# A change to a kernel

A Trainium2 kernel in raw Bass. Each change is traced through the code before it is run; then its result is given, and at the end why.

## The inputs

From the reference program:

~~~python
kernel_name = 'mk_prb_d1_jaxref_r8_8b0793'
~~~

The reference program's inputs, by name, type and shape:

~~~text
L0_attn_x: float32 [8, 512, 128]
L0_attn_Wq_down: float32 [128, 1024]
L0_attn_Wk_down: float32 [128, 1024]
L0_attn_Wv_down: float32 [128, 1024]
L0_attn_Wq_up_c: float32 [64, 4]
L0_attn_Wq_up_e: float32 [64, 4]
L0_attn_Wk_up_c: float32 [64, 4]
L0_attn_Wk_up_e: float32 [64, 4]
L0_attn_Wv_up: float32 [64, 8]
L0_attn_Wc: float32 [128, 128]
L0_ffn_Wqkv: float32 [6, 128, 3072]
L0_ffn_q_scale: float32 [6, 64]
L0_ffn_k_scale: float32 [6, 64]
L0_ffn_Wo: float32 [6, 1024, 128]
L0_ffn_ln_g: float32 [6, 128]
L0_ffn_ln_b: float32 [6, 128]
L0_ffn_W1: float32 [6, 128, 682]
L0_ffn_b1: float32 [6, 682]
L0_ffn_W2: float32 [6, 341, 128]
L0_ffn_b2: float32 [6, 128]
~~~

## The kernel

This version passes the check below. Parts that the changes do not touch are left out, as marked.

~~~python
import math
from contextlib import ExitStack
import numpy as np
import concourse.bass as bass
from concourse import mybir
F32, F32R, BF16 = mybir.dt.float32, mybir.dt.float32r, mybir.dt.bfloat16
ACT = mybir.ActivationFunctionType
ALU = mybir.AluOpType
AX = mybir.AxisListType
P = 128
B, T, C = 8, 512, 128
TT = T // P
NTOK = B * T
HEADS, DA, LAT = 16, 8, 64
DEPTH, D, WIN = 6, 64, 32
# ... lines 16 to 23 left out
def shape_constants():
# ... lines 25 to 27 left out
    t = np.arange(T, dtype=f32)
    freqs = (t[:, None] * inv_freq[None, :]).astype(f32)
    freqs = np.concatenate([freqs, freqs], -1)
    base = ((half + f32(0.4 * D)) / f32(1.4 * D)).astype(f32)
    power = ((t - T // 2) / (WIN // 2)).astype(f32)
    scale = (base[None, :] ** power[:, None]).astype(f32)
# ... lines 34 to 40 left out
    rot = rot.reshape(TT, P, 2, 2, D).transpose(1, 0, 2, 3, 4).astype(f32)
# ... lines 42 to 45 left out
    ca = np.concatenate([np.ones((T, 4), f32), np.cos(fr)], -1)
    sa = np.concatenate([np.zeros((T, 4), f32), np.sin(fr) * s4], -1)
    ca, sa = np.tile(ca, (1, HEADS)).T, np.tile(sa, (1, HEADS)).T
    qs = f32(1.0 / math.sqrt(DA))
    crot = np.stack([ca * qs, sa * qs, ca, sa], 1).astype(f32)
    row, key = np.arange(P), np.arange(2 * WIN)
    q = row % WIN
    ok = (key[None] >= q[:, None]) & (key[None] <= q[:, None] + WIN)
    first = ok & (key[None] >= WIN)
# ... lines 55 to 66 left out
def build(nc, ins, out, layers=DEPTH):
    ctx = ExitStack()
    with ctx:
# ... lines 70 to 73 left out
        scratch = nc.dram_tensor("x_plus_causal", [B, TT, P, C], F32, kind="Internal").ap()
        xd = ins["x"].rearrange("b (t p) c -> b p t c", p=P)
        qk_rows = nc.dram_tensor("qk_rows", [2, 2, P, 4, T], F32R, kind="Internal").ap().bitcast(F32)
# ... lines 77 to 79 left out
        xT = sb("xT", [NTOK])
        ident = sb("ident", [P])
        identb = sb("identb", [P], BF16)
        lmask = sb("lmask", [2, HP * 2 * WIN], BF16)
# ... lines 84 to 94 left out
        rot = sb("rot", [TT, 2, 2, D])
        rots = sb("rots", [TT, 2, 2, D])
        qks = sb("qks", [2, 2, D])
        xs = sb("xs", [WIN + T])
        xwin = sb("xwin", [TT, 2, 4, P], F32R)
        p2 = sb("p2", [2, HP, 2, 2 * WIN], F32R)
# ... lines 101 to 104 left out
        at = [0]
# ... lines 106 to 113 left out
        ysb = take(2, 8, HEADS * WIN)
# ... lines 115 to 117 left out
        xw = take(TT, 2, C)
        qbd = take(2, HP, 4, 2, WIN)
        kT = take(HP, WIN + T)
        assert at[0] <= AREA
        at[0] = 0
# ... lines 123 to 126 left out
        ld, lrs = take(B, T), take(B, T)
        at[0] = at_ln
        gg = take(2, 3, 512)
        uu = take(2, 3, 512)
        assert at[0] <= AREA - 4096 - HP * (WIN + T)
        at[0] = 0
        et0, et1, et2 = take(2, 4, T), take(2, 4, T - P), take(2, 4, T - P)
        v32 = take(2, TT * 4 * 2, 2, 32)
        crot = take(4, T)
        ra, rb_ = take(2, T), take(2, T)
        ysum, yraw, yT = take(T), take(T), take(2, T)
# ... lines 138 to 143 left out
        xres = take(2, TT, C)
        assert at[0] <= AREA
        xb = ysum
        wd = area[:, NTOK:NTOK + 3 * HP * P].rearrange("p (a b c) -> p a b c", a=3, b=HP)
        xtok = area[:, 0:NTOK].rearrange("p (n c) -> p n c", c=C)
        lx = xn_all.rearrange("p (b t) -> p b t", t=T)
        final = area[:, AREA - 2 * NTOK:AREA].rearrange("p (s b t c) -> p s b t c", s=2, b=B, t=TT)
        lnm, lnv, lnr = sb("lnm", [NTOK // P]), sb("lnv", [NTOK // P]), sb("lnr", [NTOK // P])
        mlp = p2[:, :, :, :, :].rearrange("p a b c d -> p (a b c d)").rearrange("p (s e t) -> p s e t", s=2, e=2)
        mlp_hi, mlp_lo = mlp[:, 0], mlp[:, 1]
        split_qk = mlp
        stacks = xwin[:, :, :, :, :].rearrange("p a b c d -> p (a b c d)").rearrange("p (s g t) -> p s g t", s=2, g=4)
        qm = xwin[:, :, :, :, :].rearrange("p a b c d -> p (a b c d)").rearrange("p (n x t) -> p n x t", n=4, x=2)
        stack_q = wqk_hi[:, :].rearrange("p (g t) -> p g t", g=4)
        stack_k = wqk_lo[:, :].rearrange("p (g t) -> p g t", g=4)
        mrows = ptT[:, :, 0:2, :]
        xs_hi, xs_lo = xwin[:, :, 0, 0, :], xwin[:, :, 1, 0, :]
        chunks = [stacks[:, i // 4, i % 4, :] for i in range(8)]
        chunks += [ptT[:, i // 2, 4 * (i % 2):4 * (i % 2) + 4, :].rearrange("p a b -> p (a b)") for i in range(4)]
        uu_hi = [chunks[0:3], chunks[3:6]]
        uu_lo = [chunks[6:9], chunks[9:12]]
        spare = sb("spare", [28])
        banks = ctx.enter_context(nc.psum_tensor("bank", [P, 8, 512], F32))
        ps = [banks[:, i, :] for i in range(8)]
        pj, rbank, sbank, tbank, ybank, mbank = ps[0:2], ps[2], ps[3], ps[4], ps[5:7], ps[7]
        S = {n: sem(n) for n in (
            "const", "xload0", "xload1", "xload2", "xload3", "c_weights", "eps_set", "wo_zero", "w_loaded", "w_loaded2", "w1_loaded", "w2_loaded",
            "wcomb_mm", "wcomb_ready",
            "ln0_mean", "ln0_sq", "ln0_rstd", "ln0_x", "xn_tr", "xT_ready", "xs_zero",
            "rows_set", "rows_out0", "rows_out1", "qk_out", "mx_out", "v32_zero", "v32_set", "nmx_zero", "c_proj", "c_half", "c_rope", "c_split",
# ... lines 174 to 180 stand in the diff
            "lx", "lx_zero", "lmean", "ldif", "lsq", "lvar", "lln", "lrs", "xn", "bias", "b1_ready", "mhi", "mlo", "gate", "gelu", "aa",
            "uu", "uh", "ul", "w2_split", "down", "mx",
            "f_in", "f_tr", "f_sum", "f_out",
        )}
        block = ctx.enter_context(nc.Block())
        def pipeline(eng, step):
            for t in range(LAG):
                step(t, 0, 0)
            with eng.Fori(0, B - 2) as i:
                for t in range(LAG, LAG + TT):
                    step(t, i, 1)
            for t in range(LAG, LAG + 2 * TT):
                step(t, B - 2, 2)
        def behind(t, i, part, lag):
            s = t - lag
            if (part == 0 and s < 0) or (part == 2 and s >= 2 * TT):
                return None
            return s % TT, i + s // TT
        SLOTS = B * 4
        FIRST, LAST = -7, 4 * (B - 1) + 9
        def valid(a):
            return 0 <= a < B
        def slot(n):
            return 0 <= n < SLOTS
        by_act = ("v", "perm")
        turn, ordinal, count = {}, {}, {"rows_read": 0, "rows_read_act": 0}
        order = []
# ... lines 208 to 231 left out
        def _(sp):
# ... lines 233 to 288 left out
            for l in range(layers + 1):
# ... lines 290 to 293 left out
                sp.wait_ge(S["w_split"], l * 8)
                sp.wait_ge(S["wvo_mm"], l * 4)
# ... lines 296 to 299 left out
                sp.dma_start(qks[:, :, :, :], ins["qks"][source].unsqueeze(0).to_broadcast([P, 2, 2, D])).then_inc(S["w_loaded"], 16)
                if l == layers:
                    break
                sp.wait_ge(S["mx"], l * B)
# ... lines 304 to 318 left out
        def _(pe):
# ... lines 320 to 326 left out
            for b in range(B):
# ... lines 328 to 337 left out
                for t in range(TT):
                    m = nc.tensor.transpose(ps[b % 4][:, t * P:(t + 1) * P], xtok[:, b * TT + t, :], ident[:, :])
# ... lines 340 to 347 left out
            def project_causal(a, side):
                o = free_banks("rope", a, side)
                for i in range(2):
                    mm(o[:, i, :], wcomb[:, 2 * side + i, :], xT[:, a * T:(a + 1) * T]).then_inc(S["c_proj"], 1)
            def causal_values(a):
                o = free_banks("v", a)
                for t in range(TT):
                    m = mm(o[:, 0, t * P:(t + 1) * P], xT[:, a * T + t * P:a * T + (t + 1) * P], wcomb[:, 4, :])
# ... lines 356 to 364 left out
            def causal_out(a):
                o = free_banks("out", a)
                pe.wait_ge(S["yT_ready"], 2 * a + 2)
                for t in range(TT):
# ... lines 369 to 371 left out
            def rows_of_scores(n, u):
                hg, x, qt = n % 4, u % 2, TT - 1 - u // 2
# ... lines 374 to 385 left out
            def columns_of_scores(n, p):
# ... lines 387 to 393 left out
                for kt, c0 in blocks:
                    for g, rows in ((0, low), (1, high)):
                        m = mm(o[g][:, c0:c0 + T - kt * P], stack_k[rows, hg, kt * P:(kt + 1) * P], qm[rows, n % 4, x, kt * P:T],
                               c0 == 0, True)
                        if kt == blocks[-1][0]:
                            m.then_inc(S["c_s2"], 1)
            def weigh_causal(n):
# ... lines 401 to 405 left out
                for kt in range(TT):
                    pe.wait_ge(S["c_sel"], 4 * n + kt + 1)
                    e, c0 = ((et0, 0), (et1, 0), (et2, 0), (et2, 2 * P))[kt]
                    for r in range(4):
                        m = mm(ps[7][32 * r:32 * r + 32, kt * P:T], v32[:, a % 2, (kt * 4 + r) * 2 + hg // 2, hg % 2, :],
                               e[:, n % 2, r, c0:c0 + T - kt * P], hg % 2 == 0 and kt == 0, hg % 2 == 1 and kt == 3)
# ... lines 412 to 451 left out
            with pe.Fori(0, layers) as l:
# ... lines 453 to 463 left out
                def step(t, i, part):
                    def g_of(bt):
                        return l * B + bt
                    def join_weights():
                        if part or t >= 4:
                            return
                        if t == 0:
                            pe.wait_ge(S["wo_zero"], 1)
                            pe.wait_ge(S["mx"], l * B)
                        pe.wait_ge(S["w_loaded"], (l + 1) * (5 * 16))
                        pe.wait_ge(S["wvo_ready"], 4 * l + t)
# ... lines 475 to 478 left out
                        m.then_inc(S["wvo_mm"], 1)
                    def project(c):
                        if not (v := behind(t, i, part, 0)):
                            return
                        tt, bt = v
                        if c == 0:
                            pe.wait_ge(S["xs_ready"], g_of(bt) * 4 + tt + 1)
                        if part == 0 and t == 0:
                            pe.wait_ge(S["w_split"], 8 * l + 2 * c + 2)
                        g = g_of(bt) * 16 + (4 * tt + c)
# ... lines 489 to 491 left out
                        split3(pj[c % 2][:, :], xs_hi[:, tt, :], xs_lo[:, tt, :], wqk_hi[:, w], wqk_lo[:, w])\
                            .then_inc(S["proj"], 1)
                    def turn_qk(c):
                        if not (v := behind(t, i, part, 1)):
                            return
                        tt, bt = v
                        g = g_of(bt) * 16 + (4 * tt + c)
                        pe.wait_ge(S["qn"], g + 7)
                        if c == 3:
                            pe.wait_ge(S["xwev"], g_of(bt) * 4 + tt + 1)
# ... lines 502 to 507 left out
                    def score(wp):
                        if not (v := behind(t, i, part, 2)):
                            return
                        tt, bt = v
                        pe.wait_ge(S["ev"], g_of(bt) * 16 + 4 * tt + 4)
                        if part == 0 and t == 2 and wp == 0:
                            pe.wait_ge(S["sub"], g_of(bt) * 8)
                            mm(sbank[:, :], identb[:, :], lmask[:, 0, :], True, False)
                        else:
                            pe.wait_ge(S["masked"], g_of(bt) * 8 + 2 * tt + wp)
                        for g in range(HP):
                            for x in range(2):
                                hp, w = 2 * (g // 2) + x, wp + 2 * (g % 2)
                                k0 = tt * P + w * WIN
                                m = mm(sbank[64 * x:64 * x + 64, g * 64:(g + 1) * 64],
                                       qbd[:, tt % 2, hp, w, :, :].rearrange("p a b -> p (a b)"),
                                       kT[:, hp, k0:k0 + 2 * WIN], False, x == 1 and g == HP - 1)
                        m.then_inc(S["score"], 1)
                    def turn_p(wp):
                        if not (v := behind(t, i, part, 3)):
                            return
                        tt, bt = v
                        m_ = g_of(bt) * 8 + 2 * tt + wp
# ... lines 531 to 536 left out
                    def weigh(lag, wp):
                        if not (v := behind(t, i, part, lag)):
                            return
                        tt, bt = v
                        m_ = g_of(bt) * 8 + 2 * tt + wp
                        pe.wait_ge(S["ptev"], m_ + 1)
                        pe.wait_ge(S["xwev"], g_of(bt) * 4 + tt + 1)
# ... lines 544 to 551 left out
                    def windows():
                        if not (v := behind(t, i, part, 1)):
                            return
                        tt, bt = v
                        g = g_of(bt) * 4 + tt
                        pe.wait_ge(S["ev"], g * 4 + 3)
                        for wp in range(2):
                            m = nc.tensor.transpose(rbank[:, wp * P:(wp + 1) * P], xs[:, tt * P + wp * WIN:(tt + 1) * P + wp * WIN],
                                                    ident[:, :])
                        m.then_inc(S["xwt"], 1)
                    def project_out(wp):
                        for lag, k in OUT_PARTS[wp]:
                            v = behind(t, i, part, lag)
                            if not v or v[0] % 2 == 0:
                                continue
                            tt, bt = v
                            hf = tt // 2
                            if k == 0:
                                pe.wait_ge(S["yev"], g_of(bt) * 8 + 2 * tt + 2)
                                pe.wait_ge(S["xupd"], g_of(bt) * 2 + hf)
                            for h in range(4 * k, 4 * k + 4):
                                m = mm(mbank[:, 0:256], wvo[:, h, :], ysb[:, hf, :, h * WIN:(h + 1) * WIN],
                                       h == 0, h == HEADS - 1)
                            if k == 3:
                                m.then_inc(S["oo"], 1)
                    if part == 2 and t == LAG + 2 * TT - 1:
                        pe.wait_ge(S["rotd"], (l + 1) * (16 * B) + 1)
                        pe.wait_ge(S["sq"], (l + 1) * (16 * B) + 1)
                        pe.wait_ge(S["ev"], (l + 1) * (16 * B))
                        pe.wait_ge(S["masked"], (l + 1) * (8 * B))
                        for b in range(4):
                            mean(b)
                    for wp in range(2):
# ... lines 585 to 593 stand in the diff
                        project_out(wp)
                    join_weights()
                pipeline(pe, step)
                for b in range(4):
                    if b == 3:
                        pe.wait_ge(S["xupd"], (l + 1) * (2 * B))
                    variance(b)
                    mean(b + 4)
                for b in range(4, B):
                    variance(b)
                pe.wait_ge(S["ldif"], (l + 1) * B)
                pe.wait_ge(S["w1_loaded"], (l + 1) * 16)
                pe.wait_ge(S["w_loaded2"], (l + 1) * (9 * 16))
                for c, (f0, fn) in enumerate(FCH):
                    for j, f in ((c, f0), (3 + c, FF + f0)):
                        m = mm(ps[3][0:fn, j:j + 1], w1[:, f:f + fn], lng[:, 1:2])
                m.then_inc(S["bias"], 1)
                def down(n, e):
                    pe.wait_ge(S["ul"], n * 3 + 3)
                    pe.wait_ge(S["mx"], n - 1 if e else n)
                    for c, (f0, fn) in enumerate(FCH):
                        mm(ps[6 + e][:, :], w2_hi[0:fn, c, :], uu_hi[e][c][0:fn], c == 0, False)
                        mm(ps[6 + e][:, :], w2_hi[0:fn, c, :], uu_lo[e][c][0:fn], False, False)
                        m = mm(ps[6 + e][:, :], w2_lo[0:fn, c, :], uu_hi[e][c][0:fn], False, c == 2)
                    m.then_inc(S["down"], 1)
                def mlp_pair(n0, first):
                    for e in range(2):
# ... lines 621 to 642 left out
                pe.wait_ge(S["w_split_a"], 2 * l + 2)
# ... lines 644 to 649 left out
            for b in range(B):
                pe.wait_ge(S["mx"], (layers - 1) * B + (b + 1 if b < 6 else B))
                for t in range(TT):
                    c0 = b * T + t * P
                    m = nc.tensor.transpose(ps[b][:, t * P:(t + 1) * P], xT[:, c0:c0 + P], ident[:, :])
                m.then_inc(S["f_tr"], 1)
        @block.scalar
        def _(act):
# ... lines 658 to 661 left out
            def turned_tokens(b):
                act.wait_ge(S["xn_tr"], b + 1)
                copy(xT[:, b * T:(b + 1) * T], ps[b % 4][:, :]).then_inc(S["xT_ready"], 1)
# ... lines 665 to 691 left out
            for side in range(2):
                copy(split_qk[:, side, 0, :], krows[:, side:side + 1].to_broadcast([P, T])).then_inc(S["rows_set"], 1)
            def exp_pair(n, p):
# ... lines 695 to 697 left out
                w = T if T_ == 0 else T - P
# ... lines 699 to 753 left out
            def heads_of_weights(l):
                act.wait_ge(S["w_loaded"], (l + 1) * (5 * 16))
                for c in range(4):
                    w = slice(c * 512, (c + 1) * 512)
                    copy(wqk_hi[:, w], wqk_raw[:, w]).then_inc(S["w_split_h"], 1)
# ... lines 759 to 761 left out
            with act.Fori(0, layers) as l:
                def heads_of_tokens(tt, bt):
                    g = (l * B + bt) * 4 + tt
                    act.wait_ge(S["xs_part"], g + 1)
                    c0 = WIN + tt * P
                    copy(xs_hi[:, tt, :], xs[:, c0:c0 + P]).then_inc(S["xs_high"], 1)
# ... lines 768 to 771 left out
                def step(t, i, part):
                    def g_of(bt):
                        return l * B + bt
                    def joined_weights():
                        if part or t >= 4:
                            return
                        act.wait_ge(S["wvo_mm"], 4 * l + t + 1)
                        copy(wvo[:, 4 * t:4 * t + 4, :], mbank[:, :].rearrange("p (a b) -> p a b", a=4))\
                            .then_inc(S["wvo_ready"], 1)
                    def square(c):
                        if not (v := behind(t, i, part, 0)):
                            return
                        tt, bt = v
                        g = g_of(bt) * 16 + (4 * tt + c)
                        act.wait_ge(S["proj"], g + 1)
                        act.wait_ge(S["ssq_raw"], g + 1 - c % 2)
                        nc.scalar.activation(sqb[:, c, :], pj[c % 2][:, :], ACT.Square).then_inc(S["sq"], 1)
                    def norms(lag, half):
                        if not (v := behind(t, i, part, lag)):
                            return
                        tt, bt = v
                        n = (g_of(bt) * 4 + tt) * 2 + half
# ... lines 794 to 800 left out
                        act.wait_ge(S["qn"], (g_of(bt) * 16 + 4 * tt + 2 * half))
                        nc.scalar.activation(rn[:, tt % 2, half, :], lnb[:, tt % 2, half, :], ACT.Exp, scale=-0.5)\
                            .then_inc(S["rn"], 1)
                    def turned_qk(c):
                        if not (v := behind(t, i, part, 1)):
                            return
                        tt, bt = v
                        act.wait_ge(S["tr"], g_of(bt) * 16 + (4 * tt + c) + 4)
                        if part == 0 and t == 1:
                            act.wait_ge(S["kT_zero"], 1)
                        if c == 0:
                            act.wait_ge(S["score"], (g_of(bt) * 4 + tt) * 2)
# ... lines 813 to 817 left out
                        else:
                            m = copy(kT[:, 4 * (c - 2):4 * (c - 2) + 4, WIN + tt * P:WIN + (tt + 1) * P],
                                     rbank[:, :].rearrange("p (j q) -> p j q", j=4))
                        m.then_inc(S["ev"], 1)
                    def exp(lag, wp):
                        if not (v := behind(t, i, part, lag)):
                            return
                        tt, bt = v
                        act.wait_ge(S["sub"], g_of(bt) * 8 + 2 * tt + wp + 1)
                        nc.scalar.activation(dd[:, wp, :], dd[:, wp, :], ACT.Exp).then_inc(S["exp"], 1)
                    def mask_ahead(lag, wp):
                        if not (v := behind(t, i, part, lag)):
                            return
                        tt, bt = v
                        act.wait_ge(S["sub"], g_of(bt) * 8 + 2 * tt + wp + 1)
                        first = tt == TT - 1 and wp == 1
                        copy(sbank[:, :], lmask[:, 0 if first else 1, :]).then_inc(S["masked"], 1)
                    def turned_p(wp):
                        if not (v := behind(t, i, part, 3)):
                            return
                        tt, bt = v
                        m_ = g_of(bt) * 8 + 2 * tt + wp
# ... lines 840 to 842 left out
                    def weighed(lag, wp):
                        if not (v := behind(t, i, part, lag)):
                            return
                        tt, bt = v
                        m_ = g_of(bt) * 8 + 2 * tt + wp
                        act.wait_ge(S["yy"], m_ * 2 + 4)
                        act.wait_ge(S["oo"], g_of(bt) * 2 + tt // 2)
                        pairs_of_windows = ysb[:, tt // 2, 4 * (tt % 2):4 * (tt % 2) + 4, :].rearrange("p (a b) n -> p b a n", b=2)
                        copy(pairs_of_windows[:, wp, :, :], banks[:, 5:7, :]).then_inc(S["yev"], 1)
                    def windows():
                        if not (v := behind(t, i, part, 1)):
                            return
                        tt, bt = v
                        g = g_of(bt) * 4 + tt
                        act.wait_ge(S["xwt"], g + 1)
                        if not (part == 0 and t - 1 < TT):
                            act.wait_ge(S["yy"], g * 4 - 10)
                        copy(xw[:, tt, :, :], rbank[:, 0:256].rearrange("p (w c) -> p w c", w=2)).then_inc(S["xwev"], 1)
                    for wp in range(2):
# ... lines 862 to 871 left out
                        elif not (part == 0 and t == 0) and (v := behind(t, i, part, -1)):
# ... lines 873 to 875 left out
                    if part == 2 and t == LAG + 2 * TT - 1:
# ... lines 877 to 886 left out
                for b in range(4):
                    inverse_deviation(b)
                    square_tokens(b + 4)
                    if b == 1:
                        act.wait_ge(S["w1_loaded"], (l + 1) * 16)
                        act.wait_ge(S["mx"], l * B)
                        copy(w1_hi[:, :], w1).then_inc(S["w_split_a"], 1)
# ... lines 894 to 931 left out
        def _(dve):
            tt_, ts_ = nc.vector.tensor_tensor, nc.vector.tensor_scalar
            def bc(v, shape, axis):
                return v.unsqueeze(axis).to_broadcast(shape)
# ... lines 936 to 939 left out
            for name, n in (("sq", 1), ("rotd", 1), ("ssq_raw", 3), ("add", 1), ("tr", 3), ("score", 2), ("yy", 2),
# ... lines 941 to 945 left out
            def normalise_tokens(q):
                dve.wait_ge(S["ln0_rstd"], 2 * q + 2)
                for i in range(8 * q, 8 * q + 8):
                    m = ts_(xtok[:, i, :], xtok[:, i, :], lnm[:, i:i + 1], lnr[:, i:i + 1], ALU.add, ALU.mult)
                m.then_inc(S["ln0_x"], 1)
            for q in range(4):
                tiles = slice(8 * q, 8 * q + 8)
                dve.wait_ge(S[f"xload{q}"], 16)
                nc.vector.tensor_reduce(lnm[:, tiles], xtok[:, tiles, :], AX.X, ALU.add).then_inc(S["ln0_mean"], 1)
# ... lines 955 to 964 left out
            def rope(a, side):
# ... lines 966 to 968 left out
                tt_(ra[:, side, :], o[:, 0, :], crot[:, 2 * side, :], ALU.mult).then_inc(S["c_half"], 1)
                dve.wait_ge(S["c_proj"], a * 4 + 2 * side + 2)
                dve.wait_ge(S["c_half"], a * 2 + side + 1)
                tt_(rb_[:, side, :], o[:, 1, :], crot[:, 2 * side + 1, :], ALU.mult).then_inc(S["rows_read"], 1)
            def maxima(n, u):
                x, qt = u % 2, TT - 1 - u // 2
# ... lines 975 to 977 left out
                nc.vector.tensor_reduce(nmx[:, n % 2, 0:16].rearrange("p (g x t) -> p g x t", g=2, t=TT)[:, :, x, qt],
                                        rows_banks("unit", n, u)[:, :, 0:(qt + 1) * P], AX.X, ALU.max, negate=True)\
                    .then_inc(S["rows_read"], 1)
            def rests_of_max(n):
                dve.wait_ge(S["c_mh"], n + 1)
                tt_(mrows[0:32, n % 2, 1, :], rows_banks("max", n)[0:32, 0, 0:P], mrows[0:32, n % 2, 0, :].bitcast(F32), ALU.subtract)\
                    .then_inc(S["rows_read"], 1)
            def causal_sum(a):
                dve.wait_ge(S["ca_mm"], a + 1)
                dve.wait_ge(S["res_in"], (a + 1) * 16)
                tt_(xres[:, 1, :, :], rows_banks("out", a)[:, 0, :].rearrange("p (t c) -> p t c", t=TT), xres[:, 0, :, :], ALU.add)\
# ... lines 989 to 1001 left out
                    causal_sum((s - 9) // 4)
                if k == 2 and valid((s + 6) // 4):
                    rope((s + 6) // 4, 1)
                maximum(4)
                maximum(5)
                if k == 1 and valid((s + 7) // 4):
                    rope((s + 7) // 4, 0)
                maximum(6)
                maximum(7)
            dve.wait_ge(S["rows_read"], count["rows_read"])
            nc.vector.memset(xs[:, 0:WIN + 1], 0.0).then_inc(S["xs_zero"], 1)
            def prepare_weights(l):
                dve.wait_ge(S["w_loaded"], (l + 1) * (5 * 16))
                for c in range(4):
                    w = slice(c * 512, (c + 1) * 512)
                    dve.wait_ge(S["w_split_h"], 4 * l + c + 1)
                    tt_(wqk_lo[:, w], wqk_raw[:, w], wqk_hi[:, w].bitcast(F32), ALU.subtract).then_inc(S["w_split"], 2)
                for s in range(2):
                    for u in range(2):
                        m = tt_(rots[:, :, s, u, :], rot[:, :, s, u, :], bc(qks[:, s, u, :], [P, TT, D], 1), ALU.mult)
                m.then_inc(S["rots_ready"], 1)
                dve.wait_ge(S["rots_ready"], l + 1)
            prepare_weights(0)
            with dve.Fori(0, layers) as l:
                def deviation(b):
                    dve.wait_ge(S["lmean"], l * B + b + 1)
                    dve.wait_ge(S["lx"], l * B + b + 1)
                    tt_(ld[:, b, :], lx[:, b, :], ps[b % 4][:, :], ALU.subtract).then_inc(S["ldif"], 1)
# ... lines 1030 to 1057 stand in the diff
                        tt, bt = v
                        g = g_of(bt) * 16 + (4 * tt + c)
                        s = c // 2
                        dve.wait_ge(S["sq"], g + 2)
                        dve.wait_ge(S["add"], g)
                        src = bc(pj[c % 2][:, :].rearrange("p (h d) -> p h d", h=8), [P, 2, 8, D], 1)
                        tt_(t12[:, c % 2, :, :].rearrange("p u (h d) -> p u h d", h=8), src,
                            bc(rots[:, tt, s, :, :], [P, 2, 8, D], 2), ALU.mult).then_inc(S["rotd"], 1)
                    def square_sums(half):
                        if not (v := behind(t, i, part, 0)):
                            return
                        tt, bt = v
                        g = g_of(bt) * 16 + (4 * tt + 2 * half)
                        dve.wait_ge(S["sq"], g + 3)
                        dve.wait_ge(S["ln_part"], g_of(bt) * 8 + 2 * tt + half)
                        nc.vector.tensor_reduce(ssq[:, tt % 2, half, :], sqb[:, 2 * half:2 * half + 2, :].rearrange("p c (h d) -> p (c h) d", h=8), AX.X, ALU.add)\
                            .then_inc(S["ssq_raw"], 2)
                    def shift(wp):
                        if not (v := behind(t, i, part, 2)):
                            return
                        tt, bt = v
                        m_ = g_of(bt) * 8 + 2 * tt + wp
                        dve.wait_ge(S["score"], m_ + 3)
                        s3 = sbank[:, :].rearrange("p (h k) -> p h k", h=HP)
                        nc.vector.tensor_reduce(smax[:, wp, :], s3, AX.X, ALU.max).then_inc(S["smax"], 1)
                        dve.wait_ge(S["smax"], m_ + 1)
                        dve.wait_ge(S["pt"], m_ + 1)
                        tt_(dd[:, wp, :].rearrange("p (h k) -> p h k", h=HP), s3,
                            bc(smax[:, wp, :], [P, HP, 64], 2), ALU.subtract).then_inc(S["sub"], 1)
                    def sums(lag, wp):
                        if not (v := behind(t, i, part, lag)):
                            return
                        tt, bt = v
                        m_ = g_of(bt) * 8 + 2 * tt + wp
                        dve.wait_ge(S["exp"], m_ + 1)
                        d3 = dd[:, wp, :].rearrange("p (h k) -> p h k", h=HP)
                        nc.vector.tensor_reduce(ssum[:, wp, :], d3, AX.X, ALU.add).then_inc(S["ssum"], 1)
                        dve.wait_ge(S["ssum"], m_ + 1)
                        nc.vector.reciprocal(srec[:, wp, :], ssum[:, wp, :]).then_inc(S["srec"], 1)
                    def shift_early():
                        if part == 2 and t == LAG + 2 * TT - 2:
                            dve.wait_ge(S["oo"], (l + 1) * (2 * B))
                            dve.wait_ge(S["xupd"], (l + 1) * (2 * B) - 2)
                            nc.vector.memset(lx[64:128, :, 0:1], 0.0).then_inc(S["lx_zero"], 1)
                            dve.wait_ge(S["lx_zero"], l + 1)
                            for b in range(B - 1):
                                shift_tokens(b)
                    def update():
                        v = behind(t, i, part, LAG)
                        if not v or v[0] % 2 == 0:
                            return
                        tt, bt = v
                        hf = tt // 2
                        dve.wait_ge(S["oo"], g_of(bt) * 2 + hf + 2)
                        dst = xT[:, bass.ds(bt * T + hf * 256, 256)]
                        tt_(dst, mbank[:, 0:256], dst, ALU.add).then_inc(S["xupd"], 1)
                    if part == 2 and t == LAG + 2 * TT - 1:
                        dve.wait_ge(S["pt"], (l + 1) * (8 * B) + 2)
                        dve.wait_ge(S["tr"], (l + 1) * (16 * B) + 3)
                        dve.wait_ge(S["xwev"], (l + 1) * (4 * B))
                        for b in range(4):
                            deviation(b)
                    for wp in range(2):
                        rotate(2 * wp)
                        rotate(2 * wp + 1)
                        sums(3 - wp, 1 - wp)
                        shift(wp)
# ... lines 1125 to 1141 stand in the diff
                    nc.vector.scalar_tensor_tensor(xn_all[:, b * T:(b + 1) * T], ld[:, b, :], lng[:, 0:1], lrs[:, b, :],
                                                   ALU.mult, ALU.mult).then_inc(S["xn"], 1)
                def first_split(e):
                    src = xn_all[:, e * T:(e + 1) * T]
                    dve.wait_ge(S["xn"], l * B + e + 1)
                    nc.vector.tensor_copy(mlp_hi[:, e, :], src).then_inc(S["mhi"], 1)
                    dve.wait_ge(S["mhi"], l * B + e + 1)
                    tt_(mlp_lo[:, e, :], src, mlp_hi[:, e, :].bitcast(F32), ALU.subtract).then_inc(S["mlo"], 1)
                dve.wait_ge(S["xupd"], (l + 1) * (2 * B))
                shift_tokens(B - 1)
                dve.wait_ge(S["w_loaded2"], (l + 1) * (9 * 16))
                deviation(4)
                for b in range(B):
                    if b + 5 < B:
                        deviation(b + 5)
                    if b == 2:
                        dve.wait_ge(S["w_split_a"], 2 * l + 1)
                        tt_(w1_lo[:, :], w1, w1_hi[:, :].bitcast(F32), ALU.subtract).then_inc(S["w_split_a"], 1)
                        first_split(0)
                    gain(b)
                    if b == 3:
                        first_split(1)
                    if b == 5:
                        dve.wait_ge(S["bias"], l + 1)
                        added = ps[3][:, 0:6].rearrange("p (s c) -> p s c", s=2)
                        biases = b1[:, :].rearrange("p (s c) -> p s c", s=2)
                        last = FCH[2][1]
                        tt_(biases[:, :, 0:2], added[:, :, 0:2], biases[:, :, 0:2], ALU.add).then_inc(S["b1_ready"], 1)
                        tt_(biases[0:last, :, 2], added[0:last, :, 2], biases[0:last, :, 2], ALU.add).then_inc(S["b1_ready"], 1)
                dve.wait_ge(S["w2_split"], 2 * l + 1)
                for c, (f0, fn) in enumerate(FCH):
                    m = tt_(w2_lo[0:fn, c, :], w2[0:fn, c, :], w2_hi[0:fn, c, :].bitcast(F32), ALU.subtract)
                m.then_inc(S["w2_split"], 1)
                def split_tokens(n, first, e):
                    dve.wait_ge(S["aa"], (n - 1) * 3)
                    src = xn_all[:, bass.ds(first * T, T)]
                    nc.vector.tensor_copy(mlp_hi[:, e, :], src).then_inc(S["mhi"], 1)
                    dve.wait_ge(S["mhi"], n + 1)
                    tt_(mlp_lo[:, e, :], src, mlp_hi[:, e, :].bitcast(F32), ALU.subtract).then_inc(S["mlo"], 1)
                def gated(n, e, c):
# ... lines 1182 to 1184 left out
                    nc.vector.scalar_tensor_tensor(uu[0:fn, e, c, :], ps[3 + c][0:fn, :], b1[0:fn, c:c + 1],
                                                   gg[0:fn, e, c, :], ALU.add, ALU.mult).then_inc(S["uu"], 1)
                def add_result(n, batch, e):
                    dve.wait_ge(S["down"], n + 1)
                    dst = xT[:, bass.ds(batch * T, T)]
                    nc.vector.scalar_tensor_tensor(dst, ps[6 + e][:, :], lng[:, 2:3], dst, ALU.add, ALU.add)\
                        .then_inc(S["mx"], 1)
# ... lines 1192 to 1194 left out
                with dve.Fori(1, B // 2) as j:
                    for e in range(2):
                        n = l * B + 2 * j + e
                        split_tokens(n, 2 * j + e, e)
                        dve.wait_ge(S["ul"], (n - 2) * 3)
# ... lines 1200 to 1208 left out
            for b in range(B):
                dve.wait_ge(S["f_tr"], b + 1)
                tt_(final[:, 1, b, :, :], ps[b][:, :].rearrange("p (t c) -> p t c", t=TT), final[:, 0, b, :, :], ALU.add)\
                    .then_inc(S["f_sum"], 1)
        @block.gpsimd
        def _(pool):
            pt_ = nc.gpsimd.tensor_tensor
# ... lines 1216 to 1220 left out
            def masked_queries(n):
                pool.wait_ge(S[f"stack_q{n % 4}"], 16 * (n // 4 + 1))
                need(pool, "c_s2", 12 * (n - 3))
                for x in range(2):
                    nc.gpsimd.tensor_tensor(qm[:, n % 4, x, :], stack_q[:, n % 4, :].bitcast(F32),
                                            krows[:, 2 + x:3 + x].to_broadcast([P, T]), ALU.mult).then_inc(S["qm_ready"], 1)
            def causal_part(n, kt):
                pool.wait_ge(S["c_exp"], 12 * n + (4, 8, 12, 12)[kt])
                e, c0 = ((et0, 0), (et1, 0), (et2, 0), (et2, 2 * P))[kt]
                diagonal = e[:, n % 2, :, c0:c0 + P]
                nc.gpsimd.affine_select(diagonal, diagonal, pattern=[[0, 4], [1, P]], compare_op=ALU.is_ge, fill=zero_fill,
                                        base=0, channel_multiplier=-1).then_inc(S["c_sel"], 1)
            zero_fill = nc.gpsimd.to_reg(0.0)
            def turned_sum(a, side):
                pool.wait_ge(S["rows_read"], ordinal["rope", a, side])
                nc.gpsimd.tensor_tensor(ra[:, side, :], ra[:, side, :], rb_[:, side, :], ALU.add).then_inc(S["c_rope"], 1)
            def rests_of_turned(a, side):
                pool.wait_ge(S["c_split"], 4 * a + 2 * side + 1)
                nc.gpsimd.tensor_tensor(split_qk[:, side, 1, :], ra[:, side, :], split_qk[:, side, 0, :].bitcast(F32), ALU.subtract)\
                    .then_inc(S["c_split"], 1)
            def divided(a, j):
                pool.wait_ge(S["c_inv"], 2 * a + j + 1)
                pool.wait_ge(S["c_yraw"], 2 * a + j + 1)
                need(pool, "ca_mm", a)
                nc.gpsimd.tensor_tensor(yT[:, j, :], yraw, ysum, ALU.mult).then_inc(S["yT_ready"], 1)
            for s in range(FIRST, LAST + 1):
                k = s % 4
                if slot(s + 1):
                    masked_queries(s + 1)
                if k == 2 and valid((s + 6) // 4):
                    turned_sum((s + 6) // 4, 0)
                if k == 3 and valid((s + 5) // 4):
                    turned_sum((s + 5) // 4, 1)
                if k == 1 and valid((s - 5) // 4):
                    divided((s - 5) // 4, 0)
                if k == 3 and valid((s - 7) // 4):
                    divided((s - 7) // 4, 1)
                if slot(s - 2):
                    causal_part(s - 2, 0)
                if k == 2 and valid((s + 6) // 4):
                    rests_of_turned((s + 6) // 4, 0)
                if k == 3 and valid((s + 5) // 4):
                    rests_of_turned((s + 5) // 4, 1)
                if slot(s - 2):
                    for kt in range(1, TT):
                        causal_part(s - 2, kt)
            pool.wait_ge(S["ca_out"], B * 16)
# ... lines 1268 to 1277 stand in the diff
                        tt, bt = v
                        g = g_of(bt) * 16 + (4 * tt + c)
                        pool.wait_ge(S["tr"], g)
                        pool.wait_ge(S["rotd"], g + 2)
                        swapped = t12[:, c % 2, 1, :].rearrange("p (h e d) -> p h e d", h=8, e=2)[:, :, ::-1, :]
                        pt_(qn[:, c, :].rearrange("p (h e d) -> p h e d", h=8, e=2),
                            t12[:, c % 2, 0, :].rearrange("p (h e d) -> p h e d", h=8, e=2), swapped, ALU.add)\
                            .then_inc(S["add"], 1)
                    def scale(lag, c):
                        if not (v := behind(t, i, part, lag)):
                            return
                        tt, bt = v
                        g = g_of(bt) * 16 + (4 * tt + c)
                        half = c // 2
                        pool.wait_ge(S["rn"], g_of(bt) * 8 + (2 * tt + half + 1))
                        pool.wait_ge(S["add"], g + 2)
                        r = rn[:, tt % 2, half, 8 * (c % 2):8 * (c % 2) + 8].unsqueeze(2).to_broadcast([P, 8, D])
                        sums_of_heads = qn[:, c, :].rearrange("p (h d) -> p h d", h=8)
                        pt_(sums_of_heads, sums_of_heads, r, ALU.mult).then_inc(S["qn"], 1)
                    def normalise(lag, wp):
                        if not (v := behind(t, i, part, lag)):
                            return
                        tt, bt = v
                        m_ = g_of(bt) * 8 + 2 * tt + wp
                        pool.wait_ge(S["srec"], m_ + 1)
                        pt_(dd[:, wp, :].rearrange("p (h k) -> p h k", h=HP),
                            dd[:, wp, :].rearrange("p (h k) -> p h k", h=HP),
# ... lines 1305 to 1314 stand in the diff
                        n = l * B + 2 * j + e
                        for c, (f0, fn) in enumerate(FCH):
                            pool.wait_ge(S["uh"], n * 3 + c + 1)
                            pt_(uu_lo[e][c][0:fn], uu[0:fn, e, c, :], uu_hi[e][c][0:fn].bitcast(F32), ALU.subtract)\
                                .then_inc(S["ul"], 1)
def kernel(L0_attn_x, L0_attn_Wq_down, L0_attn_Wk_down, L0_attn_Wv_down, L0_attn_Wq_up_c, L0_attn_Wq_up_e,
           L0_attn_Wk_up_c, L0_attn_Wk_up_e, L0_attn_Wv_up, L0_attn_Wc, L0_ffn_Wqkv, L0_ffn_q_scale,
           L0_ffn_k_scale, L0_ffn_Wo, L0_ffn_ln_g, L0_ffn_ln_b, L0_ffn_W1, L0_ffn_b1, L0_ffn_W2, L0_ffn_b2):
    import concourse.bacc as bacc
    from concourse.bass_utils import run_bass_kernel_spmd
    f32 = np.float32
    def turned(w):
        return np.asarray(w).T.reshape(HP, P, C).transpose(1, 0, 2)
    def two_heads(parts):
        n = sum(p.shape[1] for p in parts)
        o = np.zeros((P, 2, n), f32)
        o[0:LAT, 0], o[LAT:P, 1] = np.concatenate(parts, 1), np.concatenate(parts, 1)
        return o
    swap4, zero4 = [1, 0, 3, 2], np.zeros((LAT, 4), f32)
    qc, qe, kc, ke, vu = (np.asarray(a) for a in (L0_attn_Wq_up_c, L0_attn_Wq_up_e, L0_attn_Wk_up_c, L0_attn_Wk_up_e,
                                                  L0_attn_Wv_up))
    W, W1, W2 = np.asarray(L0_ffn_Wqkv), np.asarray(L0_ffn_W1), np.asarray(L0_ffn_W2)
    Wo = np.asarray(L0_ffn_Wo).reshape(DEPTH, HP, 2, D, C).transpose(0, 2, 3, 1, 4)
    WvT = W[:, :, 2 * INNER:].transpose(0, 2, 1).reshape(DEPTH, HP, P, C).transpose(0, 2, 1, 3)
    qs, ks = np.asarray(L0_ffn_q_scale), np.asarray(L0_ffn_k_scale)
    half = D // 2
    qks = np.stack([np.stack([s, s], 1) for s in (qs, ks)], 1)
    wc = np.zeros((4, 2, 2 * DA, 2, C), f32)
# ... lines 1343 to 1356 left out
    out = nc.dram_tensor("out", (B, T, C), F32, kind="ExternalOutput").ap()
# ... lines 1358 to 1360 left out
~~~

## The check

Each version is built for the chip and then run in the instruction-level simulator with its race detector on. The run must end, and the outputs must be finite and agree with the reference within bounds. A version can fail by a data race, a semaphore race, a deadlock, NaN or inf, wrong values, a read of memory that it has not written, or a refusal by the build. The simulator fills memory that was never written with NaN and refuses most reads of bytes that still belong to an earlier tile.

## Change 1, to the kernel above

~~~diff
--- before.py
+++ after.py
@@ -174,7 +174,7 @@
             "stack_q0", "stack_q1", "stack_q2", "stack_q3", "stack_k0", "stack_k1", "stack_k2", "stack_k3", "qm_ready", "v_mm", "v_half",
             "rows_read", "rows_read_act", "c_s1", "c_mt", "c_mh", "mrow0", "mrow1", "mrow2", "mrow3",
             "c_s2", "c_exp", "c_sel", "c_pv", "c_perm", "c_inv", "c_yraw", "yT_ready", "ca_mm", "res_in", "ca_out",
-            "kT_zero", "w_split", "w_split_h", "w_split_a", "rots_ready", "wvo_mm", "wvo_ready", "xs_part", "xs_high", "xs_ready",
+            "kT_zero", "w_split", "w_split_h", "w_split_a", "rots_ready", "wvo_mm", "wvo_ready", "xs_part", "xs_lower", "xs_high", "xs_ready",
             "proj", "sq", "rotd", "ssq", "ssq_raw", "guard_set", "ln_part", "rn", "add", "qn", "tr", "ev", "score",
             "smax", "sub", "masked", "exp", "ssum", "srec", "pn", "pt", "ptev", "yy", "yev",
             "xwt", "xwev", "oo", "xupd",
@@ -585,9 +585,9 @@
                         turn_qk(2 * wp)
                         project(2 * wp)
                         project(2 * wp + 1)
-                        score(wp)
                         turn_p(wp)
                         weigh(4 - wp, 1 - wp)
+                        score(wp)
                         if wp == 1:
                             windows()
                         turn_qk(2 * wp + 1)
@@ -1030,28 +1030,9 @@
                 def shift_tokens(b):
                     nc.vector.tensor_copy(lx[0:64, b, :], xT[0:64, b * T:(b + 1) * T])
                     nc.vector.tensor_copy(lx[64:128, b, 1:T], xT[64:128, b * T:(b + 1) * T - 1]).then_inc(S["lx"], 1)
-                def load_tile(tt, bt, again):
-                    g = (l * B + bt) * 4 + tt
-                    if again:
-                        dve.wait_ge(S["proj"], g * 4 - 12)
-                        dve.wait_ge(S["xwt"], g - 2)
-                    c0, base = WIN + tt * P, bt * T + tt * P
-                    late = 1 if tt == 0 else 0
-                    nc.vector.tensor_copy(xs[0:64, c0:c0 + P], xT[0:64, bass.ds(base, P)])
-                    nc.vector.tensor_copy(xs[64:128, c0 + late:c0 + P], xT[64:128, bass.ds(base - 1 + late, P - late)])\
-                        .then_inc(S["xs_part"], 1)
-                def rests_of_tile(tt, bt):
-                    g = (l * B + bt) * 4 + tt
-                    c0 = WIN + tt * P
-                    dve.wait_ge(S["xs_high"], g + 1)
-                    tt_(xs_lo[:, tt, :], xs[:, c0:c0 + P], xs_hi[:, tt, :].bitcast(F32), ALU.subtract)\
-                        .then_inc(S["xs_ready"], 1)
                 def step(t, i, part):
                     def g_of(bt):
                         return l * B + bt
-                    def load_next():
-                        if v := behind(t, i, part, -2):
-                            load_tile(*v, not (part == 0 and t + 2 < TT))
                     def rotate(c):
                         if not (v := behind(t, i, part, 0)):
                             return
@@ -1125,17 +1106,8 @@
                         square_sums(wp)
                         if wp == 0:
                             update()
-                            if not (part == 0 and t == 0) and (v := behind(t, i, part, -1)):
-                                rests_of_tile(*v)
-                        else:
-                            load_next()
                     shift_early()
                 dve.wait_ge(S["mx"], l * B)
-                dve.wait_ge(S["xs_zero"], 1)
-                load_tile(0, 0, False)
-                rests_of_tile(0, 0)
-                load_tile(1, 0, False)
-                rests_of_tile(1, 0)
                 pipeline(dve, step)
                 def gain(b):
                     dve.wait_ge(S["lrs"], l * B + b + 1)
@@ -1268,10 +1240,35 @@
             pool.wait_ge(S["wcomb_ready"], 5)
             nc.gpsimd.memset(qbd.rearrange("p a b c d e -> p (a b c d e)"), 0.0)
             nc.gpsimd.memset(kT[:, :, 0:WIN], 0.0).then_inc(S["kT_zero"], 1)
+            pool.wait_ge(S["xs_zero"], 1)
             with pool.Fori(0, layers) as l:
+                def load_tile(tt, bt, again):
+                    g = (l * B + bt) * 4 + tt
+                    if again:
+                        pool.wait_ge(S["proj"], g * 4 - 12)
+                        pool.wait_ge(S["xwt"], g - 2)
+                    c0, base = WIN + tt * P, bt * T + tt * P
+                    late = 1 if tt == 0 else 0
+                    lower, upper = xs[0:64, c0:c0 + P], xs[64:128, c0 + late:c0 + P]
+                    x_lower, x_upper = xT[0:64, bass.ds(base, P)], xT[64:128, bass.ds(base - 1 + late, P - late)]
+                    pt_(lower, x_lower, xs[0:64, 0:1].to_broadcast([64, P]), ALU.subtract).then_inc(S["xs_lower"], 1)
+                    pool.wait_ge(S["xs_lower"], g + 1)
+                    pt_(upper, x_upper, xs[64:128, 0:1].to_broadcast([64, P - late]), ALU.subtract).then_inc(S["xs_part"], 1)
+                    pool.wait_ge(S["xs_part"], g + 1)
+                def rests_of_tile(tt, bt):
+                    g = (l * B + bt) * 4 + tt
+                    c0 = WIN + tt * P
+                    pool.wait_ge(S["xs_high"], g + 1)
+                    pt_(xs_lo[:, tt, :], xs[:, c0:c0 + P], xs_hi[:, tt, :].bitcast(F32), ALU.subtract)\
+                        .then_inc(S["xs_ready"], 1)
                 def step(t, i, part):
                     def g_of(bt):
                         return l * B + bt
+                    def load_next():
+                        if v := behind(t, i, part, -2):
+                            tt, bt = v
+                            pool.wait_ge(S["add"], (g_of(bt) * 4 + tt) * 4 - 4)
+                            load_tile(*v, not (part == 0 and t + 2 < TT))
                     def add(c):
                         if not (v := behind(t, i, part, 0)):
                             return
@@ -1305,10 +1302,21 @@
                             srec[:, wp, :].unsqueeze(2).to_broadcast([P, HP, 64]), ALU.mult).then_inc(S["pn"], 1)
                     for wp in range(2):
                         add(2 * wp)
+                        if wp == 1:
+                            load_next()
                         scale(1 - wp, 2 - 2 * wp)
                         scale(1 - wp, 3 - 2 * wp)
                         normalise(3 - wp, 1 - wp)
                         add(2 * wp + 1)
+                        if wp == 0 and not (part == 0 and t == 0) and (v := behind(t, i, part, -1)):
+                            rests_of_tile(*v)
+                pool.wait_ge(S["mx"], l * B)
+                pool.wait_ge(S["kT_zero"], 1)
+                pool.wait_ge(S["ul"], l * (3 * B))
+                load_tile(0, 0, False)
+                rests_of_tile(0, 0)
+                load_tile(1, 0, False)
+                rests_of_tile(1, 0)
                 pipeline(pool, step)
                 with pool.Fori(0, B // 2) as j:
                     for e in range(2):
~~~

### Trace

1. Hunks in order.
- H1 adds semaphore `xs_lower`.
- H2 moves PE `score(wp)` behind `turn_p` and `weigh`; touches sbank, tbank, ybank, `score`, `masked`, `pt`, `yy`.
- H3 and H4 remove `load_tile`, `rests_of_tile`, `load_next` and the prologue from DVE, with waits on `proj`, `xwt`, `xs_high`, `xs_zero`; the DVE `mx` wait stays.
- H5 adds them on GpSimd: copies become subtracts of `xs[:, 0:1]`; new waits on `xs_zero`, `xs_lower`, `xs_part`, `add`.
- H6 places `load_next` after `add(2)` at wp=1, `rests_of_tile` at the end of wp=0, and a prologue waiting on `mx`, `kT_zero`, `ul`.

2. Legality and values. `xs`, `xT`, `xwin` are SBUF, so GpSimd can reach them. Both inputs of each subtract start on the same partition (0 or 64), with shapes [64,128] or [64,127]. GpSimd already writes an F32R `xwin` view through `qm` and `uu_lo`; the output dtype matches DVE's former write. Column 0 of `xs` is written only by `memset(xs[:, 0:WIN + 1], 0.0).then_inc(xs_zero)`, since loads begin at c0 ≥ 32. `pool.wait_ge(S["xs_zero"], 1)` orders it, and x − 0 equals x. For tt=0, upper covers columns 33..159 from xT base..base+126, as before.

3. `xs_part` count in the prologue, l=0. Loads are g=0, 1, then step t=0 loads tile 2 (g=2). `xs_lower` and `xs_part` rise once per g, so the waits g+1 match. `rests_of_tile(0,0)` waits `xs_high` ≥ 1, `(1,0)` waits ≥ 2. Step t=0 skips rests, and t=1 takes tile 2. The ACT call sites (in 873–875 and 877–886) are left out. Per layer there are 32 loads and 32 rests, the same as on DVE.

4. New `add` wait in `load_next`. At step t the tile is G=t+2, and the wait is 4G−4 = 4t+4. `scale` waits `add` ≥ g+2 to cover add number g, so the semaphore starts at 1 (`("add", 1)`). Before `load_next`, the adds issued are 4t+3 (c=0,1,2 of tile t), giving the value 4t+4. t=0: 4; t=10: 44; last load t=29, G=31: 120, reached by 119 adds plus 1. The wait is exactly the engine's last add, so it is met.

5. Does `add(2)` depend on anything behind `load_next`? It needs `rotd` ≥ g+2 and `tr` ≥ g. `rotd` needs `sq` and `proj` of tile t, c=2. `project(0)` of tile t needs `xs_ready` t+1, posted by GpSimd at step t−1, wp=0. `tr` ≥ 4t+2 with offset 3 means turn number 4t−2, which is tile t−1, c=2, at PE step t wp=1, ahead of `project(2)`. It needs `qn` from `scale(1,2)` in GpSimd step t wp=0, which is issued earlier. No cycle arises here.

6. `load_tile` waits. `proj` ≥ 4G−12 covers all projections of tile G−4, and `xwt` ≥ G−2 covers windows of tile G−3, which overlaps tile G−4's columns. At step t that is tile t−1, done in PE step t wp=1, now after `score(1)`. Is this a cycle?
- PE step t wp=1 runs `turn_qk(2)`, `project(2,3)`, `turn_p(1)`, `weigh(3,0)`, `score(1)`, `windows`.
- `turn_p(1)` for tile t−3 presumably waits on `pn` (lines 531–536 left out). `normalise(3,1)` produces it in GpSimd step t wp=0, before `load_next`.
- `project(3)` reuses pj[1] after `rotate(1)`, which waits on `add` g, meaning add(3) of tile t−1.
- `score(1)` waits on `masked`, which ACT posts in `mask_ahead` after DVE `shift(0)` in step t. Ahead of that, `sums(3,1)` needs only `exp`.
- `windows` waits `ev` ≥ 4(t−1)+3, the evacuation of `turn_qk(2)`.

None of these needs `scale(0,·)`, `normalise(2,0)` or `add(3)` of step t. `turn_qk(3)`, which follows, waits `qn` ≥ g+7, produced at wp=0. ACT's order (862–871) is left out. ACT `norms` waits on `qn` ≥ 4tt+2·half with an apparent offset, pointing at earlier tiles.

7. `rests_of_tile` at step t wp=0, tile t+1. It waits `xs_high` ≥ t+2, from ACT's wp=0 branch, which needs `xs_part` from step t−1 wp=1. GpSimd now blocks here before `add(2)`. ACT's wp=0 work ahead of it depends on `qn`, `pn` and `add(1)` issued before the rest, so the wait is met. Read-after-write on `xs` is closed by `pool.wait_ge(S["xs_part"], g + 1)` and by `xs_high`. Write-after-read of `xs_lo[:, tt]` by tile G−4's projections is closed by the load's `proj` wait. The new load overwriting `xs` read by rests and heads of G−4 is closed through `proj`, which implies `xs_ready`, which implies `xs_high`.

8. xT against DVE `update`. Formerly both ran on DVE, with `rests_of_tile` waiting on `xs_high`, which follows `xs_part`. Can GpSimd read a column that `update` writes? Tile (tt,bt) reads base−1..base+127. `update` for half hf runs at step s+LAG with LAG ≥ 4. hf=0 (columns 0..255) runs at global tile 1, and tile 2 reads column 255.
- `update` waits `oo`, which needs `yev` of tile 1 wp 1, then `yy`, `ptev`, `pn`.
- `normalise(3,1)` of tile 1 runs on GpSimd at step 4. Tile 2's load ran at step 0, and GpSimd waited on `xs_part` after it.
- The read therefore completes before `pn`, and the chain ends in `update`.

For tt=0, late=1 avoids the previous batch's last column, so it never meets `update` of bt−1.

9. Layer start. `mx` ≥ 8l orders the MLP writes to xT. For l=0, xT comes from ACT's `turned_tokens`, ahead of the causal part. GpSimd waits `ca_out` ≥ 128 and `xs_zero`, the latter set after DVE's `rows_read` wait. The writers of xT before layer 0 are partly left out, but DVE's knowledge passes through `xs_zero`. `xs_lo` aliases `xwin`, which is also `stacks`/`uu_hi`/`uu_lo` and `qm`. `mx` follows `down`, the last reader of uu, and `ul` ≥ 24l (3 per n, 8 per layer) covers GpSimd's own writes. The `qm` reads by `c_s2` precede `ca_out`. With `again` false, the old readers of `xs` (last `windows` and projections) precede `mx` via `oo`, `xupd` and the MLP.

10. H2. `score` keeps its waits on `ev` and `masked`, and matmuls complete in program order per the Trainium skill, "TensorE: Matmul & The Clock Gate". DVE `shift(wp)` waits on `score` and on `pt` m_+1, both in the same PE pass. `turn_p(wp)` needs `pn` from scores one step older. `weigh` needs `ptev` and `xwev` and possibly `yev`, which ACT posts for earlier work. If ACT placed `turned_p` behind `mask_ahead` of the same wp, the wait would be on a score now issued after `weigh`. `weigh(3,0)` at wp=1 needs `turned_p(0)`, whose preceding scores are wp=0's, already issued. `weigh(4,1)` needs step t−1's. Neither closes a loop.

11. Removed DVE waits. `rotate` reads pj under `sq`, `update` under `oo`, and `shift_early` under `oo`/`xupd`. `lx` aliases area tiles and is guarded by those same waits. None of them used `proj`, `xwt` or `xs_high` as their only guard.

12. Weighing. No certain fault was found. The remaining risks are a deadlock through the unseen ACT order, then a race on xT or `xwin` at layer 0. The riskiest new access is GpSimd's read of xT column 255 against `update`, closed by `pool.wait_ge(S["xs_part"], g + 1)` ahead of `pn`. The forecast is a pass.

Verdict before the run: it passes the check (chance of passing: 66 in 100).

### Result

The version passed the check. It also gave the right result on a Trainium2 chip.

## Why change 1 passed

A near version failed with a data race:

~~~text
RaceCondition: Serialization hazard (Pool instruction with Q7 core 4 writing SBUF partitions 64-79 then Pool instruction with Q7 core 0 writing SBUF partitions 64-79): the earlier instruction is Pool instruction #250 and engine Pool is only synchronized with Pool instructions through #248 when the current instruction issues; two Q7 cores both reading, or both writing, the same 16 SBUF partitions at the same time can corrupt data and hang the Pool engine (seen on trn2 hardware). Make the Pool engine wait for the earlier instruction's completion before it issues the current one.
Earlier instruction:
[cut]
~~~

From that version to this one:

~~~diff
--- before.py
+++ after.py
@@ -175,5 +175,5 @@
             "rows_read", "rows_read_act", "c_s1", "c_mt", "c_mh", "mrow0", "mrow1", "mrow2", "mrow3",
             "c_s2", "c_exp", "c_sel", "c_pv", "c_perm", "c_inv", "c_yraw", "yT_ready", "ca_mm", "res_in", "ca_out",
-            "kT_zero", "w_split", "w_split_h", "w_split_a", "rots_ready", "wvo_mm", "wvo_ready", "xs_part", "xs_high", "xs_ready",
+            "kT_zero", "w_split", "w_split_h", "w_split_a", "rots_ready", "wvo_mm", "wvo_ready", "xs_part", "xs_lower", "xs_high", "xs_ready",
             "proj", "sq", "rotd", "ssq", "ssq_raw", "guard_set", "ln_part", "rn", "add", "qn", "tr", "ev", "score",
             "smax", "sub", "masked", "exp", "ssum", "srec", "pn", "pt", "ptev", "yy", "yev",
@@ -1250,7 +1250,10 @@
                     c0, base = WIN + tt * P, bt * T + tt * P
                     late = 1 if tt == 0 else 0
-                    nc.gpsimd.tensor_copy(xs[0:64, c0:c0 + P], xT[0:64, bass.ds(base, P)])
-                    nc.gpsimd.tensor_copy(xs[64:128, c0 + late:c0 + P], xT[64:128, bass.ds(base - 1 + late, P - late)])\
-                        .then_inc(S["xs_part"], 1)
+                    lower, upper = xs[0:64, c0:c0 + P], xs[64:128, c0 + late:c0 + P]
+                    x_lower, x_upper = xT[0:64, bass.ds(base, P)], xT[64:128, bass.ds(base - 1 + late, P - late)]
+                    pt_(lower, x_lower, xs[0:64, 0:1].to_broadcast([64, P]), ALU.subtract).then_inc(S["xs_lower"], 1)
+                    pool.wait_ge(S["xs_lower"], g + 1)
+                    pt_(upper, x_upper, xs[64:128, 0:1].to_broadcast([64, P - late]), ALU.subtract).then_inc(S["xs_part"], 1)
+                    pool.wait_ge(S["xs_part"], g + 1)
                 def rests_of_tile(tt, bt):
                     g = (l * B + bt) * 4 + tt
@@ -1264,4 +1267,6 @@
                     def load_next():
                         if v := behind(t, i, part, -2):
+                            tt, bt = v
+                            pool.wait_ge(S["add"], (g_of(bt) * 4 + tt) * 4 - 4)
                             load_tile(*v, not (part == 0 and t + 2 < TT))
                     def add(c):
@@ -1298,13 +1303,15 @@
                     for wp in range(2):
                         add(2 * wp)
+                        if wp == 1:
+                            load_next()
                         scale(1 - wp, 2 - 2 * wp)
                         scale(1 - wp, 3 - 2 * wp)
                         normalise(3 - wp, 1 - wp)
                         add(2 * wp + 1)
-                        if wp == 1:
-                            load_next()
-                        elif not (part == 0 and t == 0) and (v := behind(t, i, part, -1)):
+                        if wp == 0 and not (part == 0 and t == 0) and (v := behind(t, i, part, -1)):
                             rests_of_tile(*v)
                 pool.wait_ge(S["mx"], l * B)
+                pool.wait_ge(S["kT_zero"], 1)
+                pool.wait_ge(S["ul"], l * (3 * B))
                 load_tile(0, 0, False)
                 rests_of_tile(0, 0)
~~~

The weakest place was the pair of half-height GpSimd writes in `load_tile`, among 128-partition neighbours on the same queue. The near version issued `tensor_copy(xs[64:128, ...])` with no wait on the GpSimd instructions just before it. Its message names core 4, then core 0, both writing partitions 64-79. The likely pair is a 128-partition write followed by that upper write; the instructions are cut.

The Trainium skill, "GPSIMD Engine Reference", agrees that consecutive GpSimd instructions are no barrier between cores. On trn2 this has been seen to corrupt data and hang the engine, as the message says; the near version was not run on a chip.

The passing lines wait between the two writes, after them, and in all but one place before them:
- `pool.wait_ge(S["xs_lower"], g + 1)` sits between them and `pool.wait_ge(S["xs_part"], g + 1)` after them.
- In the loop, `load_next` now follows `add(2)` and waits `add` ≥ 4t+4 (4t+3 adds plus the preset 1), the completion of the instruction just issued.
- In the prologue, `kT_zero` covers the memsets, and `ul` ≥ 24l covers the last `uu_lo` write, both ahead of `load_tile(0, 0, False)`. No wait on `xs_ready` separates `rests_of_tile(0, 0)` from the lower write of `load_tile(1, 0, False)`; both of those start at partition 0, and the `xs_lower` wait still stands before the upper write.

On DVE these copies met no Q7 cores. Not run: each wait removed alone, or `tensor_copy` kept with the waits.

The trace in hindsight. The pass was reached without the deciding hazard. The trace never examined GpSimd against GpSimd across Q7 cores. Step 4 counted `add` correctly (4, 44, 120) and saw that it names the engine's last add, but tested it only for deadlock. Steps 3 and 9 treated `xs_lower`, `xs_part` and `ul` as counts or data guards. Step 12 ranked xT column 255 as riskiest. Steps 3, 6, 9 and 10 rested on left-out ACT, `turn_p` and layer-0 lines, and step 8 on an unprinted `LAG`. The run settles the deadlock doubt and the layer-0 race doubt on xT and `xwin`.

To carry over. When an operation that starts at a partition other than 0, such as `xs[64:128]`, moves onto GpSimd, check that a wait or an explicit drain covers GpSimd's own preceding instruction before it and that operation's own completion after it, even where the bytes are disjoint.
